# A change to a kernel

A Trainium2 kernel in raw Bass. Each change is traced through the code before it is run; then its result is given, and at the end why.

## The inputs

From the reference program:

~~~python
kernel_name = 'mk_cond_resid_d2_seqx_r2_8d4c5d'
~~~

The reference program's inputs, by name, type and shape:

~~~text
x: float32 [8, 1024, 512]
itok_BxS_0_999: int32 [8, 1024]
itok_BxS_0_4: int32 [8, 1024]
cond_512: float32 [8, 256]
cond_64: float32 [8, 64]
fside_Bx32_0: float32 [8, 32]
mask_BxS_ik0: int32 [8, 1024]
L0_cond_pw_g: float32 [500, 512]
L0_cond_pw_b: float32 [500, 512]
L0_cond_cp_g: float32 [5, 512]
L0_cond_cp_b: float32 [5, 512]
L0_cond_tm_g: float32 [5, 512]
L0_cond_tm_b: float32 [5, 512]
L0_cond_ms_g: float32 [3, 512]
L0_cond_ms_b: float32 [3, 512]
L0_cond_mem_W1: float32 [256, 512]
L0_cond_mem_b1: float32 [512]
L0_cond_mem_W2: float32 [512, 512]
L0_cond_mem_b2: float32 [512]
L0_cond_mem_g: float32 [512]
L0_cond_mem_be: float32 [512]
L0_cond_noi_W1: float32 [64, 512]
L0_cond_noi_b1: float32 [512]
L0_cond_noi_W2: float32 [512, 512]
L0_cond_noi_b2: float32 [512]
L0_cond_noi_g: float32 [512]
L0_cond_noi_be: float32 [512]
L0_cond_res_W1: float32 [32, 512]
L0_cond_res_b1: float32 [512]
L0_cond_res_W2: float32 [512, 512]
L0_cond_res_b2: float32 [512]
L0_cond_res_g: float32 [512]
L0_cond_res_be: float32 [512]
L0_cond_int_W1: float32 [3072, 512]
L0_cond_int_b1: float32 [512]
L0_cond_int_W2: float32 [512, 512]
L0_cond_int_b2: float32 [512]
L0_cond_int_g: float32 [512]
L0_cond_int_be: float32 [512]
L0_cond_aw: float32 [6]
L1_cond_weight: float32 [512, 512]
L1_cond_bias: float32 [512]
L1_cond_affine_w: float32 [512, 256]
L1_cond_affine_b: float32 [512]
~~~

## The kernel

This version passes the check below. Parts that the changes do not touch are left out, as marked.

~~~python
from contextlib import ExitStack
import concourse.bass as bass
from concourse import mybir
F32 = mybir.dt.float32
F32R = mybir.dt.float32r
BF16 = mybir.dt.bfloat16
I32 = mybir.dt.int32
ALU = mybir.AluOpType
ACT = mybir.ActivationFunctionType
AX = mybir.AxisListType
P = 128
D = 512
C = D // P
BATCH, SEQ = 8, 1024
TILES = BATCH * SEQ // P
PER_BATCH = SEQ // P
KINDS, SCALES = 5, 3
ROWS = BATCH + KINDS + SCALES
PARTS = 3
QUAD = 32
TROWS = PARTS * QUAD
EPS = 1e-5
DEMOD_EPS = 1e-8
CLAMP = 256.0
GAIN = 1.0 / 16.0
UNROLL = 2
FIRST = 4
LAST = TILES - 4
def build(nc, x, x_turned, sel, idx_pw, idx_kj, pw_table, kj_table, mlp_x, mlp_w1, mlp_w2, mlp_rows, beta_rows,
          int_w1, int_w2, norm_rows, aw, weight_t, affine_t, affine_b, eye, sel_cmp, out):
    with ExitStack() as ctx:
        def sb(name, shape, dt=F32):
            return ctx.enter_context(nc.sbuf_tensor(name, shape, dt))
        def sem(name):
            return ctx.enter_context(nc.semaphore(name))
        batch_rows_dram = nc.dram_tensor("batch_rows_dram", (BATCH, 2 * D), F32, kind="Internal").ap()
        wname = ("x", "t", "s", "h", "w2", "l1")
        with ExitStack() as before:
            early_hi = {n: before.enter_context(nc.sbuf_tensor(f"early_hi_{n}", [P, C, D], F32))[:] for n in wname}
            raw_w = {n: before.enter_context(nc.sbuf_tensor(f"raw_{n}", [P, C, D], F32))[:] for n in wname}
        w_hi = {n: sb(f"w_hi_{n}", [P, C, D], F32R) for n in wname}
        w_lo = {n: sb(f"w_lo_{n}", [P, C, D], F32R) for n in wname}
        norm_g = sb("norm_g", [P, 4, D])
        ident = sb("ident", [P, P])
        row_table = sb("row_table", [TROWS, D], BF16)
        cmp = sb("cmp", [TROWS, 1])
# ... lines 47 to 49 left out
        half = sb("half", [P, 1])
        batch_rows = sb("batch_rows", [P, 2, 2 * D])
        work = sb("work", [P, 22 * D])
        place = [0]
        def carve(rows):
            a = place[0]
            place[0] += rows * D
            return work[:, a:a + rows * D].rearrange("p (n d) -> p n d", n=rows)
        gb, gk, z = [None, None], [None, None], [None, None]
        gb[0] = carve(2)
# ... lines 60 to 62 left out
        gb[1], xb = carve(2), carve(2)
        hid, vs = carve(1), carve(1)
        place[0] += 2 * D
        x1, yo = carve(2), carve(2)
        assert place[0] == 22 * D
        xt = sb("xt", [P, 2, D])
# ... lines 69 to 76 left out
        ve = {n: sb(f"ve_{n}", [P, 2, 1]) for n in "xau"}
        rs = {n: sb(f"rs_{n}", [P, 2, 1]) for n in "xau"}
        stage = [work[:, (6 + 4 * k) * D:(10 + 4 * k) * D].rearrange("p (c d) -> p c d", c=4) for k in range(4)]
        mlp_w1_in, mlp_w2_in = stage[0], [early_hi[n] for n in ("l1", "w2", "x")]
# ... lines 81 to 83 left out
        affb = stage[0][0:QUAD, 2, :]
        mrows = stage[1][0:TROWS]
        mx = sb("mx", [P, 4, QUAD])
        mh = sb("mh", [TROWS, D])
        mhT = sb("mhT", [P, C, TROWS])
        rowT = sb("rowT", [P, 6, C, ROWS])
        beta = sb("beta", [QUAD, 4, D])
# ... lines 91 to 95 left out
        wsm = soft[:, 3, 0:6]
        pre = ctx.enter_context(nc.psum_tensor("pre", [P, 2, D], F32))
        tb = ctx.enter_context(nc.psum_tensor("tb", [P, 4, D], F32))
        pu = ctx.enter_context(nc.psum_tensor("pu", [P, D], F32))
        py = ctx.enter_context(nc.psum_tensor("py", [P, D], F32))
        table_sum = py[0:ROWS, :]
        ld = {n: sem(f"ld_{n}") for n in (
            "aw", "mx", "mw1", "mrows", "beta", "aff", "affb", "m0", "m1", "m2", "ident", "norm",
            "cmp", "ids", "l1", "w_m", "w_n", "w_r", "w_h", "w_t", "w_s", "w_w2")}
        aw_max, aw_exp, aw_ready = sem("aw_max"), sem("aw_exp"), sem("aw_ready")
        mlp1_mm, mlp1_add, mlp_h, h_tr, hT_ready = (sem(n) for n in ("mlp1_mm", "mlp1_add", "mlp_h", "h_tr", "hT_ready"))
        mlp2_mm = sem("mlp2_mm")
        c_var, c_rs, c_ready, c_tr, rowT_c = (sem(n) for n in ("c_var", "c_rs", "c_ready", "c_tr", "rowT_c"))
        styles_mm, styles_ready, styles_sq, sq_tr, sqT_ready = (
            sem(n) for n in ("styles_mm", "styles_ready", "styles_sq", "sq_tr", "sqT_ready"))
        wt_sq, dco_mm, dco_in, dco_root, dco_ready = (sem(n) for n in ("wt_sq", "dco_mm", "dco_in", "dco_root", "dco_ready"))
        style_stored, dcoef_stored = sem("style_stored"), sem("dcoef_stored")
        beta_tr, rowT_b = sem("beta_tr"), sem("rowT_b")
# ... lines 114 to 120 left out
        x_loaded = [sem(f"x_loaded_{u}") for u in range(2)]
# ... lines 122 to 126 left out
        style_loaded, dcoef_loaded = sem("style_loaded"), sem("dcoef_loaded")
# ... lines 128 to 132 left out
        z_ready, zg_ready, a_ready, zh_ready = sem("z_ready"), sem("zg_ready"), sem("a_ready"), sem("zh_ready")
# ... lines 134 to 139 left out
        hid_ready, u_ready, v_ready, x1_ready, x1s_ready = sem("hid_ready"), sem("u_ready"), sem("v_ready"), sem("x1_ready"), sem("x1s_ready")
        ys_ready, yb_ready, yc_ready, out_ready = sem("ys_ready"), sem("yb_ready"), sem("yc_ready"), sem("out_ready")
        def at_least(eng, s, n):
            if not isinstance(n, int) or n > 0:
                eng.wait_ge(s, n)
        def loaded(eng, sems, t, u):
            eng.wait_ge(sems[u], (t - u) * 8 + 16)
        def apart(eng):
            eng.wait_ge(ld["ident"], 16)
        def value(eng, n):
            return n if isinstance(n, int) else eng.to_reg(n)
        def batch_of(t):
            return t // PER_BATCH
        def batch_slot(t, what):
            b = batch_of(t) % 2
            if isinstance(t, int):
                return batch_rows[:, b, what * D:(what + 1) * D]
            return batch_rows[:].rearrange("p b d -> p (b d)")[:, bass.ds(b * (2 * D) + what * D, D)]
        def iterate(eng, body, between=None):
            for i in range(FIRST):
                body(i, i % 2)
                if i == 0 and between:
                    between()
            with eng.Fori(FIRST, LAST, UNROLL) as i:
                for k in range(UNROLL):
                    body(i + k, k)
            for i in range(LAST, TILES + 2):
                body(i, i % 2)
        def has(t):
            return not isinstance(t, int) or 0 <= t < TILES
        def w1_part(k):
            return int_w1[k * D:(k + 1) * D, :].rearrange("(c p) d -> p c d", p=P)
        block = ctx.enter_context(nc.Block())
        @block.sync
        def _(sp):
            def put(name, place, source):
                sp.dma_start(place, source).then_inc(ld[name], 16)
            def square(w):
                return w.rearrange("(c p) d -> p c d", p=P)
            put("aw", soft[:, 0, 0:6], aw.rearrange("(a k) -> a k", a=1).to_broadcast([P, 6]))
            put("ids", pw_ids[:], idx_pw)
            put("ids", kj_ids[:], idx_kj)
            put("mx", mx[:], mlp_x)
            put("mw1", mlp_w1_in, mlp_w1)
            put("mrows", mrows, mlp_rows)
            put("ident", ident[:], eye)
            put("beta", beta[:], beta_rows)
            put("cmp", cmp[:], sel_cmp)
            sp.dma_start(xt[:, 0, :], x[0:P, :]).then_inc(x_loaded[0], 16)
            sp.dma_start(sel_in[:, 0, :], sel[:, 0:P]).then_inc(sel_loaded[0], 16)
            put("m0", mlp_w2_in[0], square(mlp_w2[0]))
            put("m1", mlp_w2_in[1], square(mlp_w2[1]))
            put("m2", mlp_w2_in[2], square(mlp_w2[2]))
            sp.dma_start(xturn[:, 0, :, :], x_turned[:, 0:P].rearrange("(c p) t -> p c t", p=P)).then_inc(xturn_loaded[0], 16)
            put("w_h", raw_w["h"], w1_part(0))
            sp.wait_ge(mlp1_mm, 1)
            put("aff", aff_raw, affine_t.rearrange("(c p) d -> p c d", p=P))
            put("affb", affb, affine_b)
            put("w_t", raw_w["t"], w1_part(1))
            put("w_m", raw_w["x"], w1_part(2))
# ... lines 200 to 202 left out
            def load(t, u):
                apart(sp)
                at_least(sp, z_ready, t - 1)
                at_least(sp, xb_ready, t - 1)
                sp.dma_start(xt[:, u, :], x[bass.ds(t * P, P), :]).then_inc(x_loaded[u], 16)
                apart(sp)
                at_least(sp, onehot_ready, t - 1)
                sp.dma_start(sel_in[:, u, :], sel[:, bass.ds(t * P, P)]).then_inc(sel_loaded[u], 16)
                apart(sp)
                at_least(sp, lo_ready["x"], t - 1)
                sp.dma_start(xturn[:, u, :, :], x_turned[:, bass.ds(t * P, P)].rearrange("(c p) t -> p c t", p=P)).then_inc(xturn_loaded[u], 16)
            def load_row(b, what, used, arrived):
                apart(sp)
                at_least(sp, used, (b - 1) * PER_BATCH)
                if isinstance(b, int):
                    place = batch_rows[:, b % 2, what * D:(what + 1) * D]
                else:
                    place = batch_rows[:].rearrange("p b d -> p (b d)")[:, bass.ds((b % 2) * (2 * D) + what * D, D)]
                row = batch_rows_dram[bass.ds(b, 1), what * D:(what + 1) * D]
                sp.dma_start(place, row.to_broadcast([P, D])).then_inc(arrived, 16)
            def load_rows(b):
                load_row(b, 0, x1s_ready, style_loaded)
                load_row(b, 1, ys_ready, dcoef_loaded)
            def store(t, u):
                apart(sp)
                sp.wait_ge(out_ready, t + 1)
                sp.dma_start(out[bass.ds(t * P, P), :], yo[:, u, :]).then_inc(out_stored[u], 16)
            load(1, 1)
            put("norm", norm_g[:], norm_rows.rearrange("(a k) d -> a k d", a=1).to_broadcast([P, 4, D]))
# ... lines 232 to 237 left out
            def step(i, u):
                if has(i + 2):
                    load(i + 2, u)
                if has(i - 2):
                    store(i - 2, u)
# ... lines 243 to 257 left out
            for u in range(2):
                sp.wait_ge(out_stored[u], 8 * TILES)
        @block.gpsimd
        def _(pool):
            nc.gpsimd.memset(half[:], -0.5).then_inc(half_set, 1)
            pool.wait_ge(half_set, 1)
            pool.wait_ge(kj_ready, 1)
            pool.wait_ge(ld["ids"], 32)
            def gather(t, u):
                at_least(pool, h_ready, t - 1)
                at_least(pool, turned["h"], t - 1)
                count = value(pool, 2 * t + 2)
                nc.gpsimd.tensor_copy(ids_now[:, u:u + 1], pw_ids[:, bass.ds(t, 1)]).then_inc(ids_copied, 1)
                nc.gpsimd.tensor_copy(ids_now[:, 2 + u:3 + u], kj_index[:, bass.ds(t, 1)]).then_inc(ids_copied, 1)
                apart(pool)
                pool.wait_ge(ids_copied, count)
                pool.indirect_dma_start(gb[u].rearrange("p n d -> p (n d)"), None, pw_table,
                                        bass.IndirectOffsetOnAxis(ids_now[:, u:u + 1], 0)).then_inc(gb_loaded[u], 16)
                pool.indirect_dma_start(gk[u].rearrange("p n d -> p (n d)"), None, kj_table,
                                        bass.IndirectOffsetOnAxis(ids_now[:, 2 + u:3 + u], 0)).then_inc(gk_loaded[u], 16)
            def rstd(n, t, u):
                pool.wait_ge(var_ready[n], t + 1)
                nc.gpsimd.tensor_tensor(rs[n][:, u, :], ve[n][:, u, :], half[:], ALU.pow).then_inc(rstd_ready[n], 1)
            def ahead(f, v):
                rstd("x", f, v)
                pool.wait_ge(z_ready, f + 1)
                loaded(pool, gb_loaded, f, v)
                nc.gpsimd.tensor_tensor(gb[v][:, 0, :], z[v][:, 0, :], gb[v][:, 0, :], ALU.mult).then_inc(zg_ready, 1)
                pool.wait_ge(zg_ready, f + 1)
                nc.gpsimd.tensor_tensor(gb[v][:, 0, :], gb[v][:, 0, :], gb[v][:, 1, :], ALU.add).then_inc(a_ready, 1)
                rstd("a", f, v)
            def add_be(f, v):
                loaded(pool, x_loaded, f, v)
                at_least(pool, x1_ready, f - 1)
                nc.gpsimd.tensor_tensor(xb[:, v, :], xt[:, v, :], norm_g[:, 1, :], ALU.add).then_inc(xb_ready, 1)
            gather(0, 0)
            ahead(0, 0)
            pool.wait_ge(c_var, 1)
            nc.gpsimd.tensor_tensor(rs["u"][0:TROWS, 0, :], ve["u"][0:TROWS, 0, :], half[0:TROWS, :], ALU.pow).then_inc(c_rs, 1)
            pool.wait_ge(c_ready, 1)
            pool.wait_ge(styles_ready, 1)
            gather(1, 1)
            pool.wait_ge(ld["norm"], 16)
            add_be(0, 0)
            def low_w2():
                pool.wait_ge(hi_done["w2"], 1)
                nc.gpsimd.tensor_tensor(w_lo["w2"][:], raw_w["w2"], w_hi["w2"][:].bitcast(F32), ALU.subtract).then_inc(lo_done["w2"], 1)
            def body(i, u):
                f, v = i + 1, 1 - u
                if has(f):
                    ahead(f, v)
                if has(i + 2):
                    gather(i + 2, u)
                if has(i - 1):
                    rstd("u", i - 1, v)
                if has(i - 2):
                    t = i - 2
                    pool.wait_ge(ys_ready, t + 1)
                    nc.gpsimd.tensor_tensor(yo[:, u, :], yo[:, u, :], norm_g[:, 2, :], ALU.add).then_inc(yb_ready, 1)
                    apart(pool)
                    pool.wait_ge(yb_ready, t + 1)
                    nc.gpsimd.tensor_scalar(yo[:, u, :], yo[:, u, :], CLAMP, -CLAMP, ALU.min, ALU.max).then_inc(yc_ready, 1)
                    pool.wait_ge(yc_ready, t + 1)
                    nc.gpsimd.tensor_tensor(yo[:, u, :], yo[:, u, :], x1[:, u, :], ALU.add).then_inc(out_ready, 1)
                if has(i - 1):
                    t = i - 1
                    pool.wait_ge(x1_ready, t + 1)
                    pool.wait_ge(style_loaded, batch_of(t) * 16 + 16)
                    nc.gpsimd.tensor_tensor(vs[:, 0, :], x1[:, v, :], batch_slot(t, 0), ALU.mult).then_inc(x1s_ready, 1)
                if has(f):
                    add_be(f, v)
            iterate(pool, body, low_w2)
        @block.scalar
        def _(act):
            act.wait_ge(aw_max, 1)
            nc.scalar.activation(soft[:, 1, 0:6], soft[:, 0, 0:6], ACT.Exp, bias=soft[:, 2, 0:1]).then_inc(aw_exp, 1)
            act.wait_ge(mlp1_add, 1)
            nc.scalar.activation(mh[:], mh[:], ACT.Silu).then_inc(mlp_h, 1)
            def high(n, scale=None):
                nc.scalar.activation(w_hi[n][:], raw_w[n], ACT.Copy, scale=1.0 if scale is None else scale).then_inc(hi_done[n], 1)
            def split(n, bank, t):
                act.wait_ge(turned[n], t + 1)
                at_least(act, mm_done[n], t)
                nc.scalar.activation(lhs_hi[n][:].rearrange("p c t -> p (c t)"), tb[:, bank, :], ACT.Copy).then_inc(hi_ready[n], 1)
            def split_x(t, u):
                loaded(act, xturn_loaded, t, u)
                at_least(act, mm_done["x"], t)
                nc.scalar.activation(lhs_hi["x"][:], xturn[:, u, :, :], ACT.Copy).then_inc(hi_ready["x"], 1)
            split_x(0, 0)
            act.wait_ge(aw_ready, 1)
            act.wait_ge(ld["w_h"], 16)
            high("h", wsm[:, 0:1])
            act.wait_ge(ld["w_t"], 16)
            high("t", wsm[:, 1:2])
            split("t", 1, 0)
            act.wait_ge(ld["w_m"], 16)
            act.wait_ge(mlp2_mm, 3)
            nc.scalar.activation(wx_part, raw_w["x"], ACT.Copy, scale=wsm[:, 2:3]).then_inc(wm_scaled, 1)
            act.wait_ge(ld["w_s"], 16)
            high("s", wsm[:, 5:6])
            act.wait_ge(wx_sum, 1)
            high("x")
            act.wait_ge(ld["l1"], 16)
            high("l1")
            act.wait_ge(ld["w_w2"], 16)
            high("w2")
            act.wait_ge(table_mm["r"], 1)
            nc.scalar.activation(wt_squares, raw_w["l1"], ACT.Square).then_inc(wt_sq, 1)
            def root():
                act.wait_ge(dco_in, 1)
                nc.scalar.activation(newton, dcoef, ACT.Sqrt).then_inc(dco_root, 1)
            def body(i, u):
                if has(i - 1):
                    split("w2", 0, i - 1)
                if has(i):
                    split("s", 1, i)
                if has(i - 2):
                    split("l1", 2, i - 2)
                if has(i):
                    split("h", 3, i)
                if has(i + 1):
                    split_x(i + 1, 1 - u)
                    split("t", 1, i + 1)
                if has(i):
                    act.wait_ge(mm_done["h"], i + 1)
                    at_least(act, turned["w2"], i)
                    nc.scalar.activation(hid[:, 0, :], pre[:, u, :], ACT.Silu).then_inc(hid_ready, 1)
            iterate(act, body, root)
        @block.vector
        def _(dve):
            steps = [0]
            def link(ins):
                steps[0] += 1
                ins.then_inc(dve_step, 1)
                dve.wait_ge(dve_step, steps[0])
            dve.wait_ge(ld["aw"], 16)
            link(nc.vector.tensor_reduce(soft[:, 2, 1:2], soft[:, 0, 0:6], AX.X, ALU.max))
            nc.vector.tensor_scalar(soft[:, 2, 0:1], soft[:, 2, 1:2], -1.0, None, ALU.mult).then_inc(aw_max, 1)
            dve.wait_ge(aw_exp, 1)
            link(nc.vector.tensor_reduce(soft[:, 2, 2:3], soft[:, 1, 0:6], AX.X, ALU.add))
            link(nc.vector.reciprocal(soft[:, 2, 3:4], soft[:, 2, 2:3]))
            nc.vector.tensor_scalar(wsm, soft[:, 1, 0:6], soft[:, 2, 3:4], None, ALU.mult).then_inc(aw_ready, 1)
            dve.wait_ge(ld["ids"], 32)
            nc.vector.scalar_tensor_tensor(out=kj_index[:], in0=kj_ids[:, 0, :], scalar=float(SCALES), in1=kj_ids[:, 1, :],
                                           op0=ALU.mult, op1=ALU.add).then_inc(kj_ready, 1)
            nc.vector.memset(row_table[:], 0.0)
            link(nc.vector.memset(rowT[:], 0.0))
            dve.wait_ge(mlp1_mm, 1)
            dve.wait_ge(ld["mrows"], 16)
            nc.vector.tensor_tensor(mh[:], tb[0:TROWS, 3, :], mrows[:, 0, :], ALU.add).then_inc(mlp1_add, 1)
            dve.wait_ge(beta_tr, 1)
            dve.wait_ge(aw_ready, 1)
            for k, unit in enumerate((0, 1, 5)):
                src = tb[:, 2, k * C * ROWS:(k + 1) * C * ROWS].rearrange("p (c r) -> p c r", c=C)
                nc.vector.tensor_scalar(rowT[:, unit, :, :], src, wsm[:, unit:unit + 1], None, ALU.mult).then_inc(rowT_b, 1)
            dve.wait_ge(h_tr, 1)
            nc.vector.tensor_copy(mhT[:].rearrange("p c r -> p (c r)"), tb[:, 0, 0:C * TROWS]).then_inc(hT_ready, 1)
            def moments(n, src, t, u):
                count = value(dve, t + 1)
                nc.vector.bn_stats(raw[n][:, u, :], src).then_inc(stats[n], 1)
                apart(dve)
                dve.wait_ge(stats[n], count)
                nc.vector.bn_aggr(mv[n][:, u, :], raw[n][:, u, :]).then_inc(meanvar[n], 1)
                dve.wait_ge(meanvar[n], t + 1)
                nc.vector.tensor_scalar(ve[n][:, u, :], mv[n][:, u, 1:2], EPS, None, ALU.add).then_inc(var_ready[n], 1)
            def low_part(n, bank, t):
                dve.wait_ge(hi_ready[n], t + 1)
                nc.vector.tensor_tensor(lhs_lo[n][:].rearrange("p c t -> p (c t)"), tb[:, bank, :],
                                        lhs_hi[n][:].rearrange("p c t -> p (c t)").bitcast(F32), ALU.subtract).then_inc(lo_ready[n], 1)
            def low_x(t, u):
                dve.wait_ge(hi_ready["x"], t + 1)
                nc.vector.tensor_tensor(lhs_lo["x"][:], xturn[:, u, :, :], lhs_hi["x"][:].bitcast(F32), ALU.subtract).then_inc(lo_ready["x"], 1)
            def normal(f, v):
                dve.wait_ge(rstd_ready["x"], f + 1)
                at_least(dve, zg_ready, f - 1)
                at_least(dve, s_ready, f - 1)
                nc.vector.tensor_scalar(z[v][:, 0, :], xt[:, v, :], mv["x"][:, v, 0:1], rs["x"][:, v, :],
                                        ALU.subtract, ALU.mult).then_inc(z_ready, 1)
            def gated(f, v):
                dve.wait_ge(z_ready, f + 1)
                loaded(dve, gk_loaded, f, v)
                nc.vector.tensor_tensor(gk[v][:, 1, :], z[v][:, 0, :], gk[v][:, 1, :], ALU.mult).then_inc(t_ready, 1)
                nc.vector.tensor_tensor(gk[v][:, 2, :], z[v][:, 0, :], gk[v][:, 2, :], ALU.mult).then_inc(s_ready, 1)
                loaded(dve, sel_loaded, f, v)
                at_least(dve, mm_done["h"], f - 1)
                nc.vector.tensor_scalar(onehot[:, v, :], sel_in[:, v, :], cmp[:, 0:1], None, ALU.is_equal).then_inc(onehot_ready, 1)
            def second_normal(f, v):
                dve.wait_ge(rstd_ready["a"], f + 1)
                nc.vector.tensor_scalar(gb[v][:, 0, :], gb[v][:, 0, :], mv["a"][:, v, 0:1], rs["a"][:, v, :],
                                        ALU.subtract, ALU.mult).then_inc(zh_ready, 1)
                dve.wait_ge(zh_ready, f + 1)
                nc.vector.tensor_tensor(gk[v][:, 0, :], gb[v][:, 0, :], gk[v][:, 0, :], ALU.mult).then_inc(h_ready, 1)
            loaded(dve, x_loaded, 0, 0)
            moments("x", xt[:, 0, :], 0, 0)
            normal(0, 0)
            dve.wait_ge(ld["cmp"], 16)
            gated(0, 0)
            low_x(0, 0)
            dve.wait_ge(a_ready, 1)
            moments("a", gb[0][:, 0, :], 0, 0)
            second_normal(0, 0)
            dve.wait_ge(mlp2_mm, 3)
            link(nc.vector.tensor_tensor(mh[:], tb[0:TROWS, 3, :], mrows[:, 1, :], ALU.add))
            link(nc.vector.bn_stats(raw["u"][0:TROWS, 0, :], mh[:]))
            link(nc.vector.bn_aggr(mv["u"][0:TROWS, 0, :], raw["u"][0:TROWS, 0, :]))
            nc.vector.tensor_scalar(ve["u"][0:TROWS, 0, :], mv["u"][0:TROWS, 0, 1:2], EPS, None, ALU.add).then_inc(c_var, 1)
            dve.wait_ge(c_rs, 1)
            link(nc.vector.tensor_scalar(mh[:], mh[:], mv["u"][0:TROWS, 0, 0:1], rs["u"][0:TROWS, 0, :], ALU.subtract, ALU.mult))
            link(nc.vector.tensor_tensor(mh[:], mh[:], mrows[:, 2, :], ALU.mult))
            nc.vector.tensor_tensor(mh[:], mh[:], mrows[:, 3, :], ALU.add).then_inc(c_ready, 1)
            flat = "p c d -> p (c d)"
            def low(n, scale):
                dve.wait_ge(hi_done[n], 1)
                nc.vector.scalar_tensor_tensor(out=w_lo[n][:].rearrange(flat), in0=raw_w[n].rearrange(flat), scalar=scale,
                                               in1=w_hi[n][:].bitcast(F32).rearrange(flat), op0=ALU.mult, op1=ALU.subtract).then_inc(lo_done[n], 1)
            dve.wait_ge(table_mm["h"], 1)
            low("h", wsm[:, 0:1])
            dve.wait_ge(c_tr, 1)
            for m in range(3):
                src = tb[:, 3, 0:C * TROWS].rearrange("p (c r) -> p c r", c=C)[:, :, QUAD * m:QUAD * m + BATCH]
                nc.vector.tensor_scalar(rowT[:, 2 + m, :, 0:BATCH], src, wsm[:, 2 + m:3 + m], None, ALU.mult).then_inc(rowT_c, 1)
            dve.wait_ge(styles_mm, 1)
            dve.wait_ge(ld["affb"], 16)
            nc.vector.scalar_tensor_tensor(out=style, in0=tb[0:QUAD, 2, :], scalar=GAIN, in1=affb,
                                           op0=ALU.mult, op1=ALU.add).then_inc(styles_ready, 1)
            dve.wait_ge(styles_ready, 1)
            nc.vector.tensor_tensor(dcoef, style, style, ALU.mult).then_inc(styles_sq, 1)
            dve.wait_ge(ld["w_n"], 16)
            dve.wait_ge(wm_scaled, 1)
            nc.vector.scalar_tensor_tensor(out=wx_part.rearrange(flat), in0=wn_in.rearrange(flat), scalar=wsm[:, 3:4],
                                           in1=wx_part.rearrange(flat), op0=ALU.mult, op1=ALU.add).then_inc(wn_added, 1)
            dve.wait_ge(table_mm["t"], 1)
            low("t", wsm[:, 1:2])
            dve.wait_ge(sq_tr, 1)
            nc.vector.tensor_copy(sqT, tb[:, 0, 0:C * QUAD].rearrange("p (c r) -> p c r", c=C)).then_inc(sqT_ready, 1)
            dve.wait_ge(ld["w_r"], 16)
            dve.wait_ge(wn_added, 1)
            dve.wait_ge(table_mm["m"], 1)
            nc.vector.scalar_tensor_tensor(out=raw_w["x"].rearrange(flat), in0=wr_in.rearrange(flat), scalar=wsm[:, 4:5],
                                           in1=wx_part.rearrange(flat), op0=ALU.mult, op1=ALU.add).then_inc(wx_sum, 1)
            low_part("t", 1, 0)
            low("x", 1.0)
# ... lines 500 to 503 left out
            for k in range(PARTS):
# ... lines 505 to 507 left out
                else:
                    link(nc.vector.tensor_copy(part, b1r))
                    link(nc.vector.tensor_copy(mh[0:ROWS, :], part))
                    link(nc.vector.tensor_tensor(b1r, b1r, mh[0:ROWS, :], ALU.subtract))
            dve.wait_ge(ld["norm"], 16)
            def low_l1():
                dve.wait_ge(wt_sq, 1)
                low("l1", 1.0)
            def demod_in():
                low_l1()
                dve.wait_ge(dco_mm, 1)
                nc.vector.tensor_scalar(dcoef, py[0:QUAD, :], DEMOD_EPS, None, ALU.add).then_inc(dco_in, 1)
            def demod_out():
                dve.wait_ge(dco_root, 1)
                r, q = newton, mh[0:QUAD, :]
                link(nc.vector.reciprocal(r, r))
                link(nc.vector.tensor_tensor(q, r, r, ALU.mult))
                link(nc.vector.tensor_tensor(q, q, dcoef, ALU.mult))
                link(nc.vector.tensor_scalar(q, q, -0.5, 1.5, ALU.mult, ALU.add))
                nc.vector.tensor_tensor(dcoef, q, r, ALU.mult).then_inc(dco_ready, 1)
            def body(i, u):
                f, v = i + 1, 1 - u
                if has(f):
                    loaded(dve, x_loaded, f, v)
                    moments("x", xt[:, v, :], f, v)
                if has(i - 1):
                    low_part("w2", 0, i - 1)
                if has(f):
                    normal(f, v)
                if has(i):
                    low_part("s", 1, i)
                if has(f):
                    gated(f, v)
                if has(i - 2):
                    low_part("l1", 2, i - 2)
                if has(i):
                    low_part("h", 3, i)
                if isinstance(i, int) and i == 1:
                    demod_out()
                if has(f):
                    dve.wait_ge(a_ready, f + 1)
                    moments("a", gb[v][:, 0, :], f, v)
                if has(i - 1):
                    t = i - 1
                    dve.wait_ge(mm_done["w2"], t + 1)
                    at_least(dve, turned["l1"], t)
                    nc.vector.tensor_tensor(vs[:, 0, :], pu[:], norm_g[:, 3, :], ALU.add).then_inc(u_ready, 1)
                    dve.wait_ge(u_ready, t + 1)
                    moments("u", vs[:, 0, :], t, v)
                if has(f):
                    second_normal(f, v)
                if has(i - 1):
                    nc.vector.scalar_tensor_tensor(out=vs[:, 0, :], in0=vs[:, 0, :], scalar=mv["u"][:, v, 0:1], in1=norm_g[:, 0, :],
                                                   op0=ALU.subtract, op1=ALU.mult).then_inc(v_ready, 1)
                    dve.wait_ge(rstd_ready["u"], t + 1)
                    dve.wait_ge(v_ready, t + 1)
                    dve.wait_ge(xb_ready, t + 1)
                    at_least(dve, out_ready, t - 1)
                    nc.vector.scalar_tensor_tensor(out=x1[:, v, :], in0=vs[:, 0, :], scalar=rs["u"][:, v, :], in1=xb[:, v, :],
                                                   op0=ALU.mult, op1=ALU.add).then_inc(x1_ready, 1)
                if has(i - 2):
                    t = i - 2
                    dve.wait_ge(mm_done["l1"], t + 1)
                    dve.wait_ge(dcoef_loaded, batch_of(t) * 16 + 16)
                    if not isinstance(t, int) or t >= 2:
                        loaded(dve, out_stored, t - 2, u)
                    nc.vector.tensor_tensor(yo[:, u, :], py[:], batch_slot(t, 1), ALU.mult).then_inc(ys_ready, 1)
                if has(f):
                    low_x(f, v)
                    low_part("t", 1, f)
            iterate(dve, body, demod_in)
        @block.tensor
        def _(pe):
            for n in ("mx", "mw1"):
                pe.wait_ge(ld[n], 16)
            for m, chunks in enumerate(((0, 1), (2,), (3,))):
                for c in chunks:
                    last = pe.matmul(tb[QUAD * m:QUAD * (m + 1), 3, :], mx[:, c, :], stage[0][:, c, :],
                                     start=c == chunks[0], stop=c == chunks[-1])
            last.then_inc(mlp1_mm, 1)
            pe.wait_ge(ld["ident"], 16)
            pe.wait_ge(ld["beta"], 16)
            for k in range(3):
                for c in range(C):
                    at = (k * C + c) * ROWS
                    last = pe.transpose(tb[:, 2, at:at + ROWS], beta[0:ROWS, k, c * P:(c + 1) * P], ident[0:ROWS, 0:ROWS])
            last.then_inc(beta_tr, 1)
            pe.wait_ge(mlp_h, 1)
            for c in range(C):
                last = pe.transpose(tb[:, 0, c * TROWS:(c + 1) * TROWS], mh[:, c * P:(c + 1) * P], ident[0:TROWS, 0:TROWS])
            last.then_inc(h_tr, 1)
            def turn(n, bank, src):
                for c in range(C):
                    last = pe.transpose(tb[:, bank, c * P:(c + 1) * P], src[:, c * P:(c + 1) * P], ident[:])
                last.then_inc(turned[n], 1)
            pe.wait_ge(hT_ready, 1)
            for m in range(3):
                pe.wait_ge(ld[f"m{m}"], 16)
                quad = slice(QUAD * m, QUAD * (m + 1))
                for c in range(C):
                    last = pe.matmul(tb[quad, 3, :], mhT[:, c, quad], mlp_w2_in[m][:, c, :], start=c == 0, stop=c == C - 1)
                last.then_inc(mlp2_mm, 1)
            def table(n, unit, w, first=False, last_one=False):
                pe.wait_ge(ld[f"w_{n}"], 16)
                for c in range(C):
                    last = pe.matmul(table_sum, rowT[:, unit, c, :], w[:, c, :],
                                     start=first and c == 0, stop=last_one and c == C - 1)
                last.then_inc(table_mm[n], 1)
            pe.wait_ge(rowT_b, 3)
            table("h", 0, raw_w["h"], first=True)
            pe.wait_ge(t_ready, 1)
            turn("t", 1, gk[0][:, 1, :])
            pe.wait_ge(ld["aff"], 16)
            for c in range(2):
                last = pe.matmul(tb[0:QUAD, 2, :], mx[:, c, :], aff_raw[:, c, :], start=c == 0, stop=c == 1)
            last.then_inc(styles_mm, 1)
            pe.wait_ge(c_ready, 1)
            for c in range(C):
                last = pe.transpose(tb[:, 3, c * TROWS:(c + 1) * TROWS], mh[:, c * P:(c + 1) * P], ident[0:TROWS, 0:TROWS])
            last.then_inc(c_tr, 1)
            table("t", 1, raw_w["t"])
            pe.wait_ge(rowT_c, 3)
            table("m", 2, raw_w["x"])
            pe.wait_ge(styles_sq, 1)
            for c in range(C):
                last = pe.transpose(tb[:, 0, c * QUAD:(c + 1) * QUAD], dcoef[:, c * P:(c + 1) * P], ident[0:QUAD, 0:QUAD])
            last.then_inc(sq_tr, 1)
            table("s", 5, raw_w["s"])
            table("n", 3, wn_in)
            table("r", 4, wr_in, last_one=True)
            def demod():
                pe.wait_ge(sqT_ready, 1)
                pe.wait_ge(wt_sq, 1)
                for c in range(C):
                    last = pe.matmul(py[0:QUAD, :], sqT[:, c, :], wt_squares[:, c, :], start=c == 0, stop=c == C - 1)
                last.then_inc(dco_mm, 1)
            def unit(n, t, dst, start, stop):
                if isinstance(t, int) and t == 0:
                    pe.wait_ge(lo_done[n], 1)
                passes = ((lhs_hi, w_hi), (lhs_hi, w_lo), (lhs_lo, w_hi))
                for c in range(C):
                    for k, (a, b) in enumerate(passes):
                        last = pe.matmul(dst, a[n][:, c, :], b[n][:, c, :], start=start and c == 0 and k == 0,
                                         stop=stop and c == C - 1 and k == 2)
                last.then_inc(mm_done[n], 1)
            def body(i, u):
                v = 1 - u
                if has(i):
                    at_least(pe, hid_ready, i - 1)
                    pe.wait_ge(lo_ready["x"], i + 1)
                    unit("x", i, pre[:, u, :], True, False)
                if has(i - 1):
                    pe.wait_ge(hid_ready, i)
                    turn("w2", 0, hid[:, 0, :])
                if has(i):
                    pe.wait_ge(s_ready, i + 1)
                    pe.wait_ge(lo_ready["t"], i + 1)
                    turn("s", 1, gk[u][:, 2, :])
                    unit("t", i, pre[:, u, :], False, False)
                if has(i - 2):
                    pe.wait_ge(x1s_ready, i - 1)
                    at_least(pe, lo_ready["l1"], i - 2)
                    turn("l1", 2, vs[:, 0, :])
                if has(i):
                    pe.wait_ge(h_ready, i + 1)
                    at_least(pe, lo_ready["h"], i)
                    turn("h", 3, gk[u][:, 0, :])
                if has(i - 1):
                    pe.wait_ge(lo_ready["w2"], i)
                    at_least(pe, u_ready, i - 1)
                    unit("w2", i - 1, pu[:], True, True)
                if has(i - 2):
                    pe.wait_ge(lo_ready["l1"], i - 1)
                    if isinstance(i, int) and i == 2:
                        pe.wait_ge(dco_in, 1)
                    at_least(pe, ys_ready, i - 2)
                    unit("l1", i - 2, py[:], True, True)
                if has(i):
                    pe.wait_ge(lo_ready["s"], i + 1)
                    unit("s", i, pre[:, u, :], False, False)
                if has(i + 1):
                    pe.wait_ge(t_ready, i + 2)
                    turn("t", 1, gk[v][:, 1, :])
                if has(i):
                    pe.wait_ge(onehot_ready, i + 1)
                    if isinstance(i, int) and i == 0:
                        pe.wait_ge(table_ready, 1)
                    pe.matmul(pre[:, u, :], onehot[:, u, :], row_table[:], start=False, stop=False)
                    pe.wait_ge(lo_ready["h"], i + 1)
                    unit("h", i, pre[:, u, :], False, True)
            iterate(pe, body, demod)
def kernel(**inputs):
# ... lines 700 to 705 left out
    def by_tile(ids):
        return ids.reshape(TILES, P).T
    kinds, scales = a["itok_BxS_0_4"], a["mask_BxS_ik0"]
    sel = np.full((TROWS, BATCH * SEQ), -1, np.int32)
    cmp = np.zeros((TROWS, 1), f32)
    for k in range(PARTS):
# ... lines 712 to 714 left out
        sel[r + BATCH + KINDS:r + ROWS] = scales.reshape(-1)
        cmp[r:r + ROWS, 0] = [*range(BATCH), *range(KINDS), *range(SCALES)]
    mlp_x = np.zeros((P, 4, QUAD), f32)
    mlp_x[:, 0:2, 0:BATCH] = a["cond_512"].T.reshape(2, P, BATCH).transpose(1, 0, 2)
    mlp_x[0:64, 2, 0:BATCH] = a["cond_64"].T
    mlp_x[0:32, 3, 0:BATCH] = a["fside_Bx32_0"].T
    mlp_w1 = np.zeros((P, 4, D), f32)
    mlp_w1[:, 0:2] = g["mem_W1"].reshape(2, P, D).transpose(1, 0, 2)
    mlp_w1[0:64, 2] = g["noi_W1"]
    mlp_w1[0:32, 3] = g["res_W1"]
    mlp_rows = np.zeros((TROWS, 4, D), f32)
    for m, n in enumerate(("mem", "noi", "res")):
        for k, row in enumerate(("b1", "b2", "g", "be")):
            mlp_rows[QUAD * m:QUAD * (m + 1), k] = g[f"{n}_{row}"]
    beta = np.zeros((QUAD, 4, D), f32)
    beta[BATCH:BATCH + KINDS, 0] = g["cp_b"]
    beta[BATCH:BATCH + KINDS, 1] = g["tm_b"]
    beta[BATCH + KINDS:ROWS, 2] = g["ms_b"]
    beta[0:BATCH, 3] = g["int_b1"]
    arrays = {
        "x_in": a["x"].reshape(BATCH * SEQ, D),
        "x_turned": a["x"].reshape(BATCH * SEQ, D).T,
        "sel_ids": sel,
        "idx_pw": by_tile(a["itok_BxS_0_999"]),
        "idx_kj": np.stack([by_tile(kinds), by_tile(scales)], 1),
        "pw_table": np.concatenate([g["pw_g"], g["pw_b"]], 1),
        "kj_table": np.concatenate([np.repeat(g["cp_g"], SCALES, 0), np.repeat(g["tm_g"], SCALES, 0),
                                    np.tile(g["ms_g"], (KINDS, 1))], 1),
        "mlp_x": mlp_x, "mlp_w1": mlp_w1,
        "mlp_w2": np.stack([g["mem_W2"], g["noi_W2"], g["res_W2"]]),
        "mlp_rows": mlp_rows, "beta_rows": beta,
        "int_w1": g["int_W1"], "int_w2": g["int_W2"],
        "norm_rows": np.stack([g["int_g"], g["int_be"], a["L1_cond_bias"], g["int_b2"]]),
        "aw": g["aw"],
        "weight_t": a["L1_cond_weight"].T, "affine_t": a["L1_cond_affine_w"].T,
        "affine_b": np.broadcast_to(a["L1_cond_affine_b"], (QUAD, D)),
# ... lines 751 to 754 left out
    args = [nc.dram_tensor(k, v.shape, mybir.dt.from_np(v.dtype), kind="ExternalInput").ap() for k, v in arrays.items()]
    args.append(nc.dram_tensor("out", (BATCH * SEQ, D), F32, kind="ExternalOutput").ap())
# ... lines 757 to 760 left out
~~~

## The check

Each version is built for the chip and then run in the instruction-level simulator with its race detector on. The run must end, and the outputs must be finite and agree with the reference within bounds. A version can fail by a data race, a semaphore race, a deadlock, NaN or inf, wrong values, a read of memory that it has not written, or a refusal by the build. The simulator fills memory that was never written with NaN and refuses most reads of bytes that still belong to an earlier tile. The race detector takes semaphore waits and drains, with what follows from them, as order. Queue order serves between TensorE's matmuls and transposes, except in the row-tile case below; on another engine it does not order a compute instruction's write after an earlier compute instruction's read, whatever the distance. It also counts as data races, when nothing orders them, two engines on one PSUM bank and 32-partition quadrant, reads included; two matmuls from different row tiles of one tiling mode into one bank and quadrant; and two Pool instructions in which different Q7 cores both read or both write the same 16 partitions, the cores being counted from each operand's start partition. A wait on an engine's compute instruction covers its earlier compute instructions. Most reads of SBUF or PSUM bytes last written under another tensor's name are refused, padding included.

## Change 1, to the kernel above

~~~diff
--- before.py
+++ after.py
@@ -26,7 +26,7 @@
 UNROLL = 2
 FIRST = 4
 LAST = TILES - 4
-def build(nc, x, x_turned, sel, idx_pw, idx_kj, pw_table, kj_table, mlp_x, mlp_w1, mlp_w2, mlp_rows, beta_rows,
+def build(nc, x, x_turned, sel, idx_pw, idx_kj, pw_table, kj_table, mlp_x, mem_w1, noi_w1, res_w1, mlp_w2, mlp_rows, beta_rows,
           int_w1, int_w2, norm_rows, aw, weight_t, affine_t, affine_b, eye, sel_cmp, out):
     with ExitStack() as ctx:
         def sb(name, shape, dt=F32):
@@ -100,7 +100,7 @@
         py = ctx.enter_context(nc.psum_tensor("py", [P, D], F32))
         table_sum = py[0:ROWS, :]
         ld = {n: sem(f"ld_{n}") for n in (
-            "aw", "mx", "mw1", "mrows", "beta", "aff", "affb", "m0", "m1", "m2", "ident", "norm",
+            "aw", "mx", "mem", "noi", "res", "mlp_b1", "mlp_rest", "beta", "aff", "affb", "m0", "m1", "m2", "ident", "norm",
             "cmp", "ids", "l1", "w_m", "w_n", "w_r", "w_h", "w_t", "w_s", "w_w2")}
         aw_max, aw_exp, aw_ready = sem("aw_max"), sem("aw_exp"), sem("aw_ready")
         mlp1_mm, mlp1_add, mlp_h, h_tr, hT_ready = (sem(n) for n in ("mlp1_mm", "mlp1_add", "mlp_h", "h_tr", "hT_ready"))
@@ -167,6 +167,20 @@
                 body(i, i % 2)
         def has(t):
             return not isinstance(t, int) or 0 <= t < TILES
+        def draining(i):
+            return isinstance(i, int) and i >= TILES
+        def style_in(eng, ops, t, u):
+            eng.wait_ge(x1_ready, t + 1)
+            eng.wait_ge(style_loaded, batch_of(t) * 16 + 16)
+            ops.tensor_tensor(vs[:, 0, :], x1[:, u, :], batch_slot(t, 0), ALU.mult).then_inc(x1s_ready, 1)
+        def finish(eng, ops, t, u):
+            eng.wait_ge(ys_ready, t + 1)
+            ops.tensor_tensor(yo[:, u, :], yo[:, u, :], norm_g[:, 2, :], ALU.add).then_inc(yb_ready, 1)
+            apart(eng)
+            eng.wait_ge(yb_ready, t + 1)
+            ops.tensor_scalar(yo[:, u, :], yo[:, u, :], CLAMP, -CLAMP, ALU.min, ALU.max).then_inc(yc_ready, 1)
+            eng.wait_ge(yc_ready, t + 1)
+            ops.tensor_tensor(yo[:, u, :], yo[:, u, :], x1[:, u, :], ALU.add).then_inc(out_ready, 1)
         def w1_part(k):
             return int_w1[k * D:(k + 1) * D, :].rearrange("(c p) d -> p c d", p=P)
         block = ctx.enter_context(nc.Block())
@@ -176,20 +190,23 @@
                 sp.dma_start(place, source).then_inc(ld[name], 16)
             def square(w):
                 return w.rearrange("(c p) d -> p c d", p=P)
+            put("mx", mx[:], mlp_x)
+            put("res", mlp_w1_in[0:32, 3, :], res_w1)
+            put("noi", mlp_w1_in[0:64, 2, :], noi_w1)
+            put("mem", mlp_w1_in[:, 0:2, :], square(mem_w1))
             put("aw", soft[:, 0, 0:6], aw.rearrange("(a k) -> a k", a=1).to_broadcast([P, 6]))
+            put("mlp_b1", mrows[:, 0, :], mlp_rows[:, 0, :])
+            put("ident", ident[:], eye)
+            put("m0", mlp_w2_in[0], square(mlp_w2[0]))
             put("ids", pw_ids[:], idx_pw)
             put("ids", kj_ids[:], idx_kj)
-            put("mx", mx[:], mlp_x)
-            put("mw1", mlp_w1_in, mlp_w1)
-            put("mrows", mrows, mlp_rows)
-            put("ident", ident[:], eye)
+            sp.dma_start(xt[:, 0, :], x[0:P, :]).then_inc(x_loaded[0], 16)
             put("beta", beta[:], beta_rows)
+            put("m1", mlp_w2_in[1], square(mlp_w2[1]))
+            put("mlp_rest", mrows[:, 1:4, :], mlp_rows[:, 1:4, :])
+            put("m2", mlp_w2_in[2], square(mlp_w2[2]))
             put("cmp", cmp[:], sel_cmp)
-            sp.dma_start(xt[:, 0, :], x[0:P, :]).then_inc(x_loaded[0], 16)
             sp.dma_start(sel_in[:, 0, :], sel[:, 0:P]).then_inc(sel_loaded[0], 16)
-            put("m0", mlp_w2_in[0], square(mlp_w2[0]))
-            put("m1", mlp_w2_in[1], square(mlp_w2[1]))
-            put("m2", mlp_w2_in[2], square(mlp_w2[2]))
             sp.dma_start(xturn[:, 0, :, :], x_turned[:, 0:P].rearrange("(c p) t -> p c t", p=P)).then_inc(xturn_loaded[0], 16)
             put("w_h", raw_w["h"], w1_part(0))
             sp.wait_ge(mlp1_mm, 1)
@@ -310,20 +327,10 @@
                     gather(i + 2, u)
                 if has(i - 1):
                     rstd("u", i - 1, v)
-                if has(i - 2):
-                    t = i - 2
-                    pool.wait_ge(ys_ready, t + 1)
-                    nc.gpsimd.tensor_tensor(yo[:, u, :], yo[:, u, :], norm_g[:, 2, :], ALU.add).then_inc(yb_ready, 1)
-                    apart(pool)
-                    pool.wait_ge(yb_ready, t + 1)
-                    nc.gpsimd.tensor_scalar(yo[:, u, :], yo[:, u, :], CLAMP, -CLAMP, ALU.min, ALU.max).then_inc(yc_ready, 1)
-                    pool.wait_ge(yc_ready, t + 1)
-                    nc.gpsimd.tensor_tensor(yo[:, u, :], yo[:, u, :], x1[:, u, :], ALU.add).then_inc(out_ready, 1)
-                if has(i - 1):
-                    t = i - 1
-                    pool.wait_ge(x1_ready, t + 1)
-                    pool.wait_ge(style_loaded, batch_of(t) * 16 + 16)
-                    nc.gpsimd.tensor_tensor(vs[:, 0, :], x1[:, v, :], batch_slot(t, 0), ALU.mult).then_inc(x1s_ready, 1)
+                if has(i - 2) and not draining(i):
+                    finish(pool, nc.gpsimd, i - 2, u)
+                if has(i - 1) and not draining(i):
+                    style_in(pool, nc.gpsimd, i - 1, v)
                 if has(f):
                     add_be(f, v)
             iterate(pool, body, low_w2)
@@ -403,13 +410,8 @@
             nc.vector.memset(row_table[:], 0.0)
             link(nc.vector.memset(rowT[:], 0.0))
             dve.wait_ge(mlp1_mm, 1)
-            dve.wait_ge(ld["mrows"], 16)
+            dve.wait_ge(ld["mlp_b1"], 16)
             nc.vector.tensor_tensor(mh[:], tb[0:TROWS, 3, :], mrows[:, 0, :], ALU.add).then_inc(mlp1_add, 1)
-            dve.wait_ge(beta_tr, 1)
-            dve.wait_ge(aw_ready, 1)
-            for k, unit in enumerate((0, 1, 5)):
-                src = tb[:, 2, k * C * ROWS:(k + 1) * C * ROWS].rearrange("p (c r) -> p c r", c=C)
-                nc.vector.tensor_scalar(rowT[:, unit, :, :], src, wsm[:, unit:unit + 1], None, ALU.mult).then_inc(rowT_b, 1)
             dve.wait_ge(h_tr, 1)
             nc.vector.tensor_copy(mhT[:].rearrange("p c r -> p (c r)"), tb[:, 0, 0:C * TROWS]).then_inc(hT_ready, 1)
             def moments(n, src, t, u):
@@ -450,13 +452,8 @@
             loaded(dve, x_loaded, 0, 0)
             moments("x", xt[:, 0, :], 0, 0)
             normal(0, 0)
-            dve.wait_ge(ld["cmp"], 16)
-            gated(0, 0)
-            low_x(0, 0)
-            dve.wait_ge(a_ready, 1)
-            moments("a", gb[0][:, 0, :], 0, 0)
-            second_normal(0, 0)
             dve.wait_ge(mlp2_mm, 3)
+            dve.wait_ge(ld["mlp_rest"], 16)
             link(nc.vector.tensor_tensor(mh[:], tb[0:TROWS, 3, :], mrows[:, 1, :], ALU.add))
             link(nc.vector.bn_stats(raw["u"][0:TROWS, 0, :], mh[:]))
             link(nc.vector.bn_aggr(mv["u"][0:TROWS, 0, :], raw["u"][0:TROWS, 0, :]))
@@ -465,6 +462,17 @@
             link(nc.vector.tensor_scalar(mh[:], mh[:], mv["u"][0:TROWS, 0, 0:1], rs["u"][0:TROWS, 0, :], ALU.subtract, ALU.mult))
             link(nc.vector.tensor_tensor(mh[:], mh[:], mrows[:, 2, :], ALU.mult))
             nc.vector.tensor_tensor(mh[:], mh[:], mrows[:, 3, :], ALU.add).then_inc(c_ready, 1)
+            dve.wait_ge(beta_tr, 1)
+            dve.wait_ge(aw_ready, 1)
+            for k, unit in enumerate((0, 1, 5)):
+                src = tb[:, 2, k * C * ROWS:(k + 1) * C * ROWS].rearrange("p (c r) -> p c r", c=C)
+                nc.vector.tensor_scalar(rowT[:, unit, :, :], src, wsm[:, unit:unit + 1], None, ALU.mult).then_inc(rowT_b, 1)
+            dve.wait_ge(ld["cmp"], 16)
+            gated(0, 0)
+            low_x(0, 0)
+            dve.wait_ge(a_ready, 1)
+            moments("a", gb[0][:, 0, :], 0, 0)
+            second_normal(0, 0)
             flat = "p c d -> p (c d)"
             def low(n, scale):
                 dve.wait_ge(hi_done[n], 1)
@@ -542,8 +550,6 @@
                     low_part("l1", 2, i - 2)
                 if has(i):
                     low_part("h", 3, i)
-                if isinstance(i, int) and i == 1:
-                    demod_out()
                 if has(f):
                     dve.wait_ge(a_ready, f + 1)
                     moments("a", gb[v][:, 0, :], f, v)
@@ -565,6 +571,8 @@
                     at_least(dve, out_ready, t - 1)
                     nc.vector.scalar_tensor_tensor(out=x1[:, v, :], in0=vs[:, 0, :], scalar=rs["u"][:, v, :], in1=xb[:, v, :],
                                                    op0=ALU.mult, op1=ALU.add).then_inc(x1_ready, 1)
+                    if draining(i):
+                        style_in(dve, nc.vector, t, v)
                 if has(i - 2):
                     t = i - 2
                     dve.wait_ge(mm_done["l1"], t + 1)
@@ -572,26 +580,24 @@
                     if not isinstance(t, int) or t >= 2:
                         loaded(dve, out_stored, t - 2, u)
                     nc.vector.tensor_tensor(yo[:, u, :], py[:], batch_slot(t, 1), ALU.mult).then_inc(ys_ready, 1)
+                    if draining(i):
+                        finish(dve, nc.vector, t, u)
                 if has(f):
                     low_x(f, v)
                     low_part("t", 1, f)
+                if isinstance(i, int) and i == 1:
+                    demod_out()
             iterate(dve, body, demod_in)
         @block.tensor
         def _(pe):
-            for n in ("mx", "mw1"):
+            pe.wait_ge(ld["mx"], 16)
+            for m, n, chunks, rows in ((2, "res", (3,), 32), (1, "noi", (2,), 64), (0, "mem", (0, 1), P)):
                 pe.wait_ge(ld[n], 16)
-            for m, chunks in enumerate(((0, 1), (2,), (3,))):
                 for c in chunks:
-                    last = pe.matmul(tb[QUAD * m:QUAD * (m + 1), 3, :], mx[:, c, :], stage[0][:, c, :],
+                    last = pe.matmul(tb[QUAD * m:QUAD * (m + 1), 3, :], mx[0:rows, c, :], mlp_w1_in[0:rows, c, :],
                                      start=c == chunks[0], stop=c == chunks[-1])
             last.then_inc(mlp1_mm, 1)
             pe.wait_ge(ld["ident"], 16)
-            pe.wait_ge(ld["beta"], 16)
-            for k in range(3):
-                for c in range(C):
-                    at = (k * C + c) * ROWS
-                    last = pe.transpose(tb[:, 2, at:at + ROWS], beta[0:ROWS, k, c * P:(c + 1) * P], ident[0:ROWS, 0:ROWS])
-            last.then_inc(beta_tr, 1)
             pe.wait_ge(mlp_h, 1)
             for c in range(C):
                 last = pe.transpose(tb[:, 0, c * TROWS:(c + 1) * TROWS], mh[:, c * P:(c + 1) * P], ident[0:TROWS, 0:TROWS])
@@ -607,6 +613,12 @@
                 for c in range(C):
                     last = pe.matmul(tb[quad, 3, :], mhT[:, c, quad], mlp_w2_in[m][:, c, :], start=c == 0, stop=c == C - 1)
                 last.then_inc(mlp2_mm, 1)
+            pe.wait_ge(ld["beta"], 16)
+            for k in range(3):
+                for c in range(C):
+                    at = (k * C + c) * ROWS
+                    last = pe.transpose(tb[:, 2, at:at + ROWS], beta[0:ROWS, k, c * P:(c + 1) * P], ident[0:ROWS, 0:ROWS])
+            last.then_inc(beta_tr, 1)
             def table(n, unit, w, first=False, last_one=False):
                 pe.wait_ge(ld[f"w_{n}"], 16)
                 for c in range(C):
@@ -718,10 +730,6 @@
     mlp_x[:, 0:2, 0:BATCH] = a["cond_512"].T.reshape(2, P, BATCH).transpose(1, 0, 2)
     mlp_x[0:64, 2, 0:BATCH] = a["cond_64"].T
     mlp_x[0:32, 3, 0:BATCH] = a["fside_Bx32_0"].T
-    mlp_w1 = np.zeros((P, 4, D), f32)
-    mlp_w1[:, 0:2] = g["mem_W1"].reshape(2, P, D).transpose(1, 0, 2)
-    mlp_w1[0:64, 2] = g["noi_W1"]
-    mlp_w1[0:32, 3] = g["res_W1"]
     mlp_rows = np.zeros((TROWS, 4, D), f32)
     for m, n in enumerate(("mem", "noi", "res")):
         for k, row in enumerate(("b1", "b2", "g", "be")):
@@ -740,7 +748,7 @@
         "pw_table": np.concatenate([g["pw_g"], g["pw_b"]], 1),
         "kj_table": np.concatenate([np.repeat(g["cp_g"], SCALES, 0), np.repeat(g["tm_g"], SCALES, 0),
                                     np.tile(g["ms_g"], (KINDS, 1))], 1),
-        "mlp_x": mlp_x, "mlp_w1": mlp_w1,
+        "mlp_x": mlp_x, "mem_w1": g["mem_W1"], "noi_w1": g["noi_W1"], "res_w1": g["res_W1"],
         "mlp_w2": np.stack([g["mem_W2"], g["noi_W2"], g["res_W2"]]),
         "mlp_rows": mlp_rows, "beta_rows": beta,
         "int_w1": g["int_W1"], "int_w2": g["int_W2"],
~~~

### Trace

1. The hunks in order.
 - `build` takes `mem_w1, noi_w1, res_w1` for `mlp_w1`. `ld` gains `mem, noi, res, mlp_b1, mlp_rest` and loses `mw1, mrows`.
 - New helpers `draining`, `style_in`, `finish` touch `vs`, `x1`, `yo`, `x1s_ready`, `yb_ready`, `yc_ready`, `out_ready`.
 - The sync queue reorders its loads and splits those of `mlp_w1_in` (stage[0]) and `mrows` (stage[1]).
 - The Pool body uses the helpers and skips both when `draining(i)`.
 - The vector prologue waits on `mlp_b1` and later `mlp_rest`. The `rowT_b` block and `gated(0,0)` through `second_normal(0,0)` move below `c_ready`.
 - The vector body moves `demod_out` to the end of trip 1 and takes over the draining work.
 - TensorE runs MLP layer 1 as res, noi, mem with K of 32, 64, 128 into tb bank 3. The beta transposes into bank 2 move after `mlp2_mm`.
 - The host arrays match the new arguments.

2. Names and shapes. `arrays` lists `mlp_x, mem_w1, noi_w1, res_w1, mlp_w2`, the order of the `build` parameters. `square(mem_w1)` turns 256 rows into [128, 2, 512], which is `mlp_w1_in[:, 0:2, :]`. `noi_w1` is [64, 512] and `res_w1` is [32, 512], equal to their slices. No `ld["mw1"]` or `ld["mrows"]` remains in printed code.

3. Layer 1 on TensorE. Could it read unwritten bytes? `mlp_w1_in[0:rows, c, :]` limits the read to 32 rows of chunk 3, 64 of chunk 2 and 128 of chunks 0 and 1, exactly what the three DMAs write, each waited at 16. Operands start at partition 0 and outputs at 64, 32 and 0. The three groups share bank 3 but each has its own quadrant, and the Trainium skill's PSUM page makes the cleared zero region bank × quadrant, so no `start` clears another group's bits. The row tiles differ in size but never meet in one quadrant. `mlp1_mm` sits on the last issued matmul, and the TensorE page has matmuls complete in program order. This part holds.

4. `mrows`. Row 0 is waited through `mlp_b1` before `mlp1_add`. Rows 1 to 3 are waited through `mlp_rest` before `mrows[:, 1, :]` is read, and that wait also stands ahead of the reads of rows 2 and 3. Each semaphore has one DMA, so 16 means landed.

5. Beta transposes. TensorE now waits `ld["beta"]`, writes bank 2, increments `beta_tr`, and then waits `rowT_b >= 3`. The vector engine gives `rowT_b` after `c_ready`. Does `c_ready` need anything TensorE issues after the `rowT_b` wait? The vector chain needs `mlp2_mm` = 3, which TensorE gives before that wait. TensorE does not block it; the chain also depends on `c_rs`, which Pool gives.

6. Pool against the reordered vector prologue. The Pool prologue is untouched:
 `gather(0, 0)`, `ahead(0, 0)`, `pool.wait_ge(c_var, 1)`, then the pow on `rs["u"]` with `.then_inc(c_rs, 1)`.
 Inside `ahead(0, 0)`: `rstd("x", 0, 0)` needs `var_ready["x"] >= 1`. The vector engine gives it in `moments("x", xt[:, 0, :], 0, 0)`, which is still early. `z_ready >= 1` comes from `normal(0, 0)`, also still early. `zg_ready` and `a_ready` are Pool's own increments. The last line is `rstd("a", f, v)`, which begins with `pool.wait_ge(var_ready["a"], 1)`.

7. Who gives `var_ready["a"]`? The only printed increment is `...then_inc(var_ready[n], 1)` inside `moments`, with n = "a". The first such call is `moments("a", gb[0][:, 0, :], 0, 0)` on the vector engine. Before the change it stood before `dve.wait_ge(mlp2_mm, 3)`, so Pool could leave `ahead` and reach `c_var`. After the change the vector order is:
 - `moments("x")`, `normal(0, 0)`;
 - `dve.wait_ge(mlp2_mm, 3)`, `dve.wait_ge(ld["mlp_rest"], 16)`;
 - bias add, `bn_stats`, `bn_aggr`, `.then_inc(c_var, 1)`;
 - `dve.wait_ge(c_rs, 1)`;
 - the scaling chain and `c_ready`, then the `rowT_b` block;
 - `gated(0, 0)`, `low_x(0, 0)`, `dve.wait_ge(a_ready, 1)`, `moments("a", ...)`.
 The vector engine stands at `c_rs >= 1` with `c_rs` = 0. Pool stands at `var_ready["a"] >= 1` with the value 0.

8. Is there another source for either? `c_rs` is incremented once, on Pool, after `ahead(0, 0)`. The declarations of `var_ready` fall in left-out lines, but every printed use is indexed by n and counts to t + 1 per name, as with separate semaphores. Even the `c_var` increment goes to its own semaphore, not to `var_ready["u"]`. The second `moments("a", ...)` is in the vector body, further behind the same wait. A wait blocks everything later on its own sequencer, so neither engine can step past. The cycle does not depend on timing.

9. The others then pile up. TensorE stops at `rowT_b >= 3` after the beta transposes, since that block lies behind `c_rs`. The scalar engine gets past `mlp2_mm` = 3 only if it passes `split("t", 1, 0)`, whose `turned["t"]` needs TensorE's `turn("t", ...)` behind `rowT_b`, so it stops there. No engine is left to break the ring.

10. Remaining places. In `demod_out` at the end of trip 1, `dco_root` comes from the scalar engine after its trip 0, and the dcoef row is first used at trip 2; the stores on sync are partly left out. At i = TILES the vector engine runs `style_in` for t = TILES-1 and `finish` for TILES-2, and at TILES+1 `finish` for TILES-1. Pool skips exactly these, so the counts of `x1s_ready` and `out_ready` still reach TILES. `style_in` writes `vs` after waiting on its own `x1_ready`, which covers the read of `vs`. In `finish` each step waits on the previous one's semaphore, and all operands are SBUF. No fault appears there.

11. Before the stall nothing printed shows a race: the early DMAs write disjoint places, each with its wait. The `mh` reuse before the stall is ordered by `h_tr`. The fault met first, certain on every schedule, is the ring `c_rs` → Pool `rstd("a", 0, 0)` → `var_ready["a"]` → vector wait on `c_rs`. The forecast is a deadlock in the prologue.

Verdict before the run: it deadlocks (chance of passing: 2 in 100).

### Result

The version deadlocked.

~~~text
DeadlockException: Deadlock detected!
simulate(): machine quiescent with 11 timeline(s) still parked — deadlock:
  Core 0: PL waits for DVE, DVE waits for PL.
  The program has branches, so an instruction said to be still to come may never run.
  Core 0: PL is stuck at I-432 (TensorTensor, kernel.py:297): var_ready_a (Sem200) is 0 and must be >= 1. DVE I-1149 (TensorScalarPtr, kernel.py:424) would add 1, but comes 15 instructions after I-1124, where DVE is stuck; 9 more instructions would add to it.
  Core 0: DVE is stuck at I-1124 (TensorScalarPtr, kernel.py:462): c_rs (Sem135) is 0 and must be >= 1. PL I-434 (TensorTensor, kernel.py:313) would add 1, but comes 1 instruction after I-432, where PL is stuck.
  Core 0: PE is stuck at I-1912 (EventSemaphore, just before kernel.py:625): rowT_b (Sem152) is 0 and must be >= 3. DVE I-1131 (TensorScalarPtr, kernel.py:469) would add 1, but comes 4 instructions after I-1124, where DVE is stuck; 2 more instructions would add to it.
  Core 0: SP is stuck at I-89 (DMACopy, kernel.py:252): styles_read
~~~

## Trying a fix

Steps 6 to 8 found this. Pool's I-432 is `rstd("a", 0, 0)`, waiting for `var_ready_a` at 1; DVE's I-1124 waits for `c_rs` at 1. Each increment, I-1149 and I-434, stands behind the other's wait. Splitting Pool's `ahead` before that last call keeps DVE's new order.

~~~diff
--- before.py
+++ after.py
@@ -303,5 +303,4 @@
                 pool.wait_ge(zg_ready, f + 1)
                 nc.gpsimd.tensor_tensor(gb[v][:, 0, :], gb[v][:, 0, :], gb[v][:, 1, :], ALU.add).then_inc(a_ready, 1)
-                rstd("a", f, v)
             def add_be(f, v):
                 loaded(pool, x_loaded, f, v)
@@ -312,4 +311,5 @@
             pool.wait_ge(c_var, 1)
             nc.gpsimd.tensor_tensor(rs["u"][0:TROWS, 0, :], ve["u"][0:TROWS, 0, :], half[0:TROWS, :], ALU.pow).then_inc(c_rs, 1)
+            rstd("a", 0, 0)
             pool.wait_ge(c_ready, 1)
             pool.wait_ge(styles_ready, 1)
@@ -324,4 +324,5 @@
                 if has(f):
                     ahead(f, v)
+                    rstd("a", f, v)
                 if has(i + 2):
                     gather(i + 2, u)
~~~

Pool now gives `a_ready`, answers `c_var` with `c_rs`, and only then waits for `var_ready["a"]`. DVE can therefore reach `moments("a")`, and Pool's next instruction serves `second_normal`. The body keeps its order and every count stays the same. The vector work for the last tiles follows Pool's increments through `out_ready` and the TensorE waits. The main remaining risk is the moved `demod_out`, whose buffers and sync waits lie partly in left-out lines. Chance of passing: 82 in 100.

The patched version passed the check.

The run confirms that the ring is gone and that the moved `demod_out` and the draining trips pass; the patched version was not run on a chip. The patch cures the fault and keeps the vector engine's new order. `c_rs` still stands behind tile 0's `gather` and what is left of `ahead(0, 0)`, which is the `rstd("x", ...)` instruction, the multiply and the add. The three hunks were tested only together.

## Why change 1 failed

The deciding rule comes from the code and the message: a wait holds back everything later on its own engine, and here each increment sat behind the other's wait. In the passing kernel the same two waits were harmless, because `moments("a", ...)` stood before the `c_var` and `c_rs` chain. A chip would hang too. The Trainium skill's page on debugging hangs names an unsatisfiable set of semaphore waits as a usual cause.

The trace in hindsight. The forecast was right, and by the real cause. Steps 6 and 7 decided it, by setting Pool's unchanged order against the new vector order. Step 8 rested partly on left-out declarations of `var_ready`; the message settles that doubt by naming `var_ready_a` as its own semaphore. Step 9's TensorE stop at `rowT_b >= 3` is confirmed as well. Step 10 on the draining trips and `demod_out` was not reached by the failing run, but the patched version keeps those lines and passes. The trace named no second fault, and none showed.

To carry over. When a block of one engine's code moves past a wait, list the semaphores the block increments. Then check that nothing on the way to the increment which that wait needs, on its engine or through other engines, must first wait for one of the increments that the block gives.
